# A change to a kernel

A Trainium2 kernel in raw Bass. Each change is traced through the code before it is run; then its result is given, and at the end why.

## The inputs

From the reference program:

~~~python
kernel_name = 'mk_decoder_preln_d1_seqx_r8_86ae63'
~~~

The reference program's inputs, by name, type and shape:

~~~text
x: float32 [32, 128, 128]
ctx_1024: float32 [32, 128, 128]
mask_BxSxS2_ik0: int32 [32, 128, 128]
L0_attn_ln_g: float32 [128]
L0_attn_ln_b: float32 [128]
L0_attn_w_qkv: float32 [128, 384]
L0_attn_b_qkv: float32 [384]
L0_attn_w_rel: float32 [8, 16]
L0_attn_w_out: float32 [128, 128]
L0_attn_b_out: float32 [128]
L0_xattn_Wq: float32 [128, 128]
L0_xattn_bq: float32 [128]
L0_xattn_Wk: float32 [128, 128]
L0_xattn_bk: float32 [128]
L0_xattn_Wv: float32 [128, 128]
L0_xattn_bv: float32 [128]
L0_xattn_Wo: float32 [128, 128]
L0_xattn_bo: float32 [128]
L0_ffn_w_gate: float32 [512, 128]
L0_ffn_w_up: float32 [512, 128]
L0_ffn_w_down: float32 [128, 512]
~~~

## The kernel

This version passes the check below. Parts that the changes do not touch are left out, as marked.

~~~python
from contextlib import ExitStack
import numpy as np
import concourse.bass as bass
from concourse import mybir
F32 = mybir.dt.float32
BF16 = mybir.dt.bfloat16
F16 = mybir.dt.float16
I32 = mybir.dt.int32
ALU = mybir.AluOpType
ACT = mybir.ActivationFunctionType
AX = mybir.AxisListType
B, S, D, H, HD, F = 32, 128, 128, 16, 8, 512
CH = 4
HC = H // CH
PARTS = 3
# ... lines 16 to 19 left out
M_ROWS = 2
# ... lines 21 to 24 left out
FRONT_S, A_S, B_S, FRONT_X, A_X, B_X, POST_X, FFN2 = 0, 2, 3, 4, 5, 6, 7, 8
CTX_T = 3
V_S = 1
LN_S = -1
DEPTH = 8
# ... lines 30 to 36 stand in the diff
X_CUTS = (0, 2, 8, B)
WARM = 4
STACK_LOADS = 3 * len(REL_PAIRS) + 2
class Seq:
    def __init__(self, turn, base):
        self.turn, self.base, self.parity = turn, base, base % 2
    def count(self, per=1, upto=None):
        return self.turn * (UNROLL * per) + (self.base * per + (per if upto is None else upto))
    def parity_count(self, per=1):
        return self.turn * (UNROLL // 2 * per) + (self.base // 2 + 1) * per
    def at(self):
        return bass.ds(self.turn * UNROLL + self.base, 1)
    def before(self, n):
        in_loop = not isinstance(self.turn, int)
        return Seq(self.turn, self.base - n) if in_loop or self.base >= n else None
# ... lines 52 to 54 left out
    def seq(self, lag):
        in_loop = not isinstance(self.turn, int)
        return Seq(self.turn, self.base - lag) if in_loop or 0 <= self.base - lag < B else None
def layer(nc, x, ctx, mask, w_self, w_cross, w_ffn, w_down, cols, w_out_s, w_out_x, bo_rows,
          rel_w, rel_const, scratch, scratch_rel, out):
    es = ExitStack()
    with es:
        def sb(name, shape, dt=F32):
            return es.enter_context(nc.sbuf_tensor(name, shape, dt))
# ... lines 64 to 66 left out
        w_qkv = {"S": sb("w_self_sb", [D, 3, D]), "X": sb("w_cross_sb", [D, 3, D])}
        w_o = {"S": sb("w_out_s_sb", [D, D]), "X": sb("w_out_x_sb", [D, D])}
# ... lines 69 to 72 left out
        shift = {"S": sb("shift_s", [S, D]), "X": sb("shift_x", [S, D])}
        qk_bias = {"S": sb("qk_bias_s", [D, 2]), "X": sb("qk_bias_x", [D, 2])}
        v_bias = sb("v_bias", [D, 2])
        v_bias_wide = sb("v_bias_wide", [D, 2, S])
        ident = sb("ident", [128, 128])
        ident_bf = sb("ident_bf", [128, 128], BF16)
# ... lines 79 to 87 left out
        half_gate = sb("half_gate", [D, 1])
        half_gate_up = sb("half_gate_up", [D, 2])
        ones_bf = sb("ones_bf", [128, 128], BF16)
        relw = sb("relw", [D, 2])
# ... lines 92 to 98 stand in the diff
        stack_k = {a: sb(f"stack_k_{a}", [128, 2, H * S], BF16) for a in "SX"}
        v_aug = {a: sb(f"v_aug_{a}", [S, 2, H // 2, 4, 16]) for a in "SX"}
        mask_bias = sb("mask_bias", [S, 2, S], BF16)
        stats = {k: sb(f"stats_{k}", [S, 6]) for k in "SXF"}
        mv = {k: sb(f"mv_{k}", [S, 2]) for k in "SXF"}
        veps = {k: sb(f"veps_{k}", [S, 1]) for k in "SXF"}
        rstd = {k: sb(f"rstd_{k}", [S, 1]) for k in "SXF"}
        xn = {k: sb(f"xn_{k}", [S, D]) for k in "SXF"}
        xnT = {k: sb(f"xnT_{k}", [D, 2, S]) for k in "SX"}
        qk = {a: sb(f"qk_{a}", [D, 2, S]) for a in "SX"}
# ... lines 109 to 117 stand in the diff
        oT = {a: sb(f"oT_{a}", [D, S]) for a in "SX"}
        amax_y = sb("amax_y", [S, 1])
        y_step = sb("y_step", [S, 1])
        y_inv = sb("y_inv", [S, 1])
# ... lines 122 to 135 left out
        hT = sb("hT", [128, CH, S], BF16)
        ps = [es.enter_context(nc.psum_tensor(f"bank{n}", [128, 512], F32)) for n in range(8)]
        bank_a, bank_b, bank_o = ps[0:2], ps[2:4], ps[4]
        bank_t, bank_s, bank_p = ps[5], ps[6], ps[7]
        def quarter(bank, n):
            return bank[:, n * 128:(n + 1) * 128]
# ... lines 142 to 149 stand in the diff
            "max_X max_hi_S max_hi_X max_lo_S max_lo_X maxT_ps_S maxT_ps_X maxT_S maxT_X max_in_S0 max_in_S1 "
            "max_in_X0 max_in_X1 score_b_S score_b_X exp_S exp_X av_S av_X o_raw_S o_raw_X o_ps_S o_ps_X "
            "inv_sum_S inv_sum_X o_norm_S o_norm_X oT_ps_S oT_ps_X oT_S oT_X proj_S proj_X res_S res_X res_F "
            "amax_y y_step y_inv y_q yT_ps yT gate_half y_step2 h_unit gate_up tanh h_gate h amax_h h_unit127 "
            "h_step h_inv h_scale down_scale h_q hT_ps hT down out_stored ffn_sums"
        ).split()
        sems = {n: sem("s_" + n) for n in names}
        def first_head(c):
            return H // 2 * (c // 2) + c % 2
# ... lines 159 to 170 left out
        def _(sp):
# ... lines 172 to 178 left out
            load(w_qkv["S"][:], w_self, "qkv_loaded")
# ... lines 180 to 184 left out
            load(w_qkv["X"][:], w_cross, "attn_loaded")
# ... lines 186 to 188 left out
            sp.wait_ge(sems["dve_const"], REL_SPLIT)
            sp.dma_start(scratch_rel.rearrange("o r t -> r o t"), rel_parts[:].rearrange("r o n t -> r (o n) t"))\
                .then_inc(sems["rel_out"], 16)
            sp.wait_ge(sems["pool_const"], ONES)
            for a in "SX":
                sp.dma_start(stack_k[a][A_ROWS[a]:A_ROWS[a] + M_ROWS, :, :].rearrange("r p (h t) -> r (p h) t", h=H),
                             ones_bf[0:M_ROWS, :].unsqueeze(1).to_broadcast([M_ROWS, 2 * H, S]))\
                    .then_inc(sems["stack_ready"], 16)
# ... lines 197 to 199 left out
            for q_part, k_parts in REL_PAIRS:
                rows = slice(row, row + k_parts * HD)
                row += k_parts * HD
                sp.dma_start(stack_k["S"][rows, :, :],
                             rel[0:k_parts].rearrange("o d n -> (o d) n").unsqueeze(1)
                             .to_broadcast([k_parts * HD, 2, H * S])).then_inc(sems["stack_ready"], 16)
                for p in range(2):
                    sp.dma_start(stack_q["S"][rows, p, :],
                                 rel[PARTS + q_part].unsqueeze(0).to_broadcast([k_parts, HD, H * S]))\
                        .then_inc(sems["stack_ready"], 16)
            def parts_out(a, b):
# ... lines 211 to 213 left out
                free = b.before(2) and value(sp, b.before(2).parity_count(16 * (1 + PARTS)))
                sp.wait_ge(sems["dve_const"], REL_SPLIT)
                sp.wait_ge(sems["part3_" + a], made)
                if free:
                    sp.wait_ge(sems[f"stack_in_{a}{b.parity}"], free)
                sp.dma_start(scratch[a][b.parity].rearrange("o r t -> r o t"),
                             qk_parts[a][:].rearrange("r o n t -> r (o n) t"))\
                    .then_inc(sems["parts_out_" + a], 16)
            def stack_in(a, b):
# ... lines 223 to 225 left out
                free = b.before(2) and value(sp, b.before(2).count(CH))
                sp.wait_ge(sems["dve_const"], REL_SPLIT)
                sp.wait_ge(sems["parts_out_" + a], there)
                if free:
                    sp.wait_ge(sems["score_b_" + a], free)
                parts = scratch[a][b.parity].rearrange("o (d h) t -> o d (h t)", d=HD)
                sp.dma_start(stack_q[a][0:QK_ROWS, b.parity, :],
                             parts[0:PARTS].rearrange("o d n -> (o d) n").unsqueeze(1)
                             .to_broadcast([PARTS * HD, PARTS, H * S]))\
                    .then_inc(sems[f"stack_in_{a}{b.parity}"], 16)
                for n in range(PARTS):
                    sp.dma_start(stack_k[a][PARTS * HD * n:PARTS * HD * (n + 1), b.parity, :],
                                 parts[PARTS:].rearrange("o d n -> d o n"))\
                        .then_inc(sems[f"stack_in_{a}{b.parity}"], 16)
            def max_in(a, b):
# ... lines 241 to 243 left out
                free = b.before(2) and value(sp, b.before(2).count(CH))
                sp.wait_ge(sems["dve_const"], REL_SPLIT)
                sp.wait_ge(sems["maxT_" + a], made)
                if free:
                    sp.wait_ge(sems["score_b_" + a], free)
                r = A_ROWS[a]
                sp.dma_start(stack_q[a][r:r + M_ROWS, b.parity, :], neg_maxT[a][:])\
                    .then_inc(sems[f"max_in_{a}{b.parity}"], 16)
            def ctx_load(b):
                if not b:
                    return
# ... lines 255 to 262 stand in the diff
                    return
                if b.before(2):
                    free = value(sp, b.before(2).count())
                    sp.wait_ge(sems["dve_const"], REL_SPLIT)
                    sp.wait_ge(sems["mask_bias"], free)
                sp.dma_start(mask_in[:, b.parity, :], mask[b.at(), :, :].rearrange("b s t -> (b s) t"))\
                    .then_inc(sems[f"mask_loaded{b.parity}"], 16)
            def store(b):
# ... lines 271 to 273 left out
                sp.wait_ge(sems["dve_const"], REL_SPLIT)
                sp.wait_ge(sems["res_F"], made)
                sp.dma_start(out[b.at(), :, :].rearrange("b s d -> (b s) d"),
                             x_all[:, b.at(), :].rearrange("s b d -> s (b d)")).then_inc(sems["out_stored"], 16)
            def step(st):
# ... lines 279 to 290 stand in the diff
            sp.wait_ge(sems["out_stored"], 16 * B)
        @block.gpsimd
        def _(pool):
            n = 0
            def const(instruction):
                nonlocal n
                instruction.then_inc(sems["pool_const"], 1)
                n += 1
                pool.wait_ge(sems["pool_const"], n)
            const(pool.memset(ones[:], 1.0))
            const(pool.memset(ones_bf[:], 1.0))
            assert n == ONES
            for t in (ident, ident_bf, ident_h):
                const(pool.memset(t[:], 0.0))
                const(pool.affine_select(out=t[:], in_=t[:], compare_op=ALU.not_equal, fill=1.0, base=0,
                                         pattern=[[-1, 128]], channel_multiplier=1))
            const(pool.memset(round16[:], ROUND16))
            const(pool.memset(minus_round16[:], -ROUND16))
            const(pool.memset(minus_half[:], -0.5))
# ... lines 310 to 315 stand in the diff
                    return
                scale, offset = (1.0 + EPS, EPS * EPS) if k == "S" else (1.0, EPS)
                made = value(pool, b.count())
                pool.wait_ge(sems["dve_const"], REL_SPLIT)
# ... lines 320 to 326 left out
            def add_shift(a, b):
# ... lines 328 to 330 left out
                xb = x_all[:, b.at(), :].rearrange("s b d -> s (b d)")
# ... lines 332 to 347 left out
            def max_parts(a, b):
                if not b:
                    return
                taken = value(pool, b.count(CH))
                free = b.before(1) and value(pool, b.before(1).count())
                pool.wait_ge(sems["dve_const"], REL_SPLIT)
# ... lines 354 to 362 stand in the diff
                    return
                there = value(pool, b.parity_count(16))
                free = b.before(2) and value(pool, b.before(2).count(CH))
                pool.wait_ge(sems["dve_const"], REL_SPLIT)
                pool.wait_ge(sems[f"mask_loaded{b.parity}"], there)
                if free:
                    pool.wait_ge(sems["score_b_X"], free)
                pool.tensor_scalar(mask_bias[:, b.parity, :],
                                   mask_in[:, b.parity, :],
# ... lines 372 to 386 left out
            def step(st):
                if st.base == POST_X:
                    pool.wait_ge(sems["ffn_const"], FFN_CONST)
                max_parts("X", st.seq(B_X))
# ... lines 391 to 398 left out
                rest("S", st.seq(FRONT_S))
                part3("S", st.seq(FRONT_S))
# ... lines 401 to 403 left out
            pool.wait_ge(sems["dve_const"], DVE_CONST)
# ... lines 405 to 407 left out
        def _(act):
            act.wait_ge(sems["pool_const"], POOL_CONST)
            act.wait_ge(sems["dve_const"], DVE_CONST)
            def exp(a, st, b, c):
# ... lines 412 to 428 stand in the diff
                if not b:
                    return
                act.wait_ge(sems["av_" + a], b.count(CH))
                if a == "S":
                    if st.seq(POST_X):
                        act.wait_ge(sems["o_ps_X"], st.seq(POST_X).count())
                    elif st.seq(B_S + 1):
                        act.wait_ge(sems["o_ps_S"], st.seq(B_S + 1).count())
                else:
                    if st.seq(B_S + 1):
                        act.wait_ge(sems["o_ps_S"], st.seq(B_S + 1).count())
                    elif st.seq(POST_X + 1):
                        act.wait_ge(sems["o_ps_X"], st.seq(POST_X + 1).count())
                copy(o_raw[:].rearrange("p c s -> p (c s)"), bank_o[:, 0:256]).then_inc(sems["o_raw_" + a], 1)
            def xnT_out(a, st, b):
                if not b:
# ... lines 445 to 464 stand in the diff
                act.wait_ge(sems["qk_ps_" + a], b.count())
                if a == "S" and st.seq(V_S):
                    act.wait_ge(sems["v_ps_S"], st.seq(V_S).count())
                if b.before(1):
                    act.wait_ge(sems["rest_" + a], b.before(1).count())
                for m, name in enumerate(("q_", "k_")):
                    act.activation(qk[a][:, m, :], quarter(bank_p, m), ACT.Identity,
                                   bias=qk_bias[a][:, m:m + 1]).then_inc(sems[name + a], 1)
            def part1(a, b):
# ... lines 474 to 478 left out
                copy(qk_parts[a][:, :, 0, :], qk[a][:]).then_inc(sems["part1_" + a], 1)
            def part2(a, b):
# ... lines 481 to 483 left out
                copy(qk_parts[a][:, :, 1, :], qk_rest[a][:]).then_inc(sems["part2_" + a], 1)
# ... lines 485 to 492 left out
            def v_out(a, st, b):
# ... lines 494 to 496 left out
                if b.before(2):
                    act.wait_ge(sems["av_" + a], b.before(2).count(CH))
                copy(v_aug[a][:, b.parity, :, 0:4:3, 0:HD],
                     quarter(bank_p, 3 if a == "X" else 2).rearrange("s (j u d) -> s j u d", u=2, d=HD))\
                         .then_inc(sems["v_" + a], 1)
            def yT_out(st, b):
# ... lines 503 to 507 left out
                act.activation(yT[:], half_words.bitcast(F16), ACT.Identity, bias=minus_round16[:, 0:1])\
                    .then_inc(sems["yT"], 1)
            def maxT_out(a, b):
# ... lines 511 to 513 left out
                if b.before(1) is not None:
                    act.wait_ge(sems[f"max_in_{a}{b.before(1).parity}"], b.before(1).parity_count(16))
                copy(neg_maxT[a][:], half_words.bitcast(BF16)[0:M_ROWS * H, :]).then_inc(sems["maxT_" + a], 1)
            def oT_out(a, st, b):
# ... lines 518 to 524 left out
                copy(oT[a][:], quarter(bank_s, 1)).then_inc(sems["oT_" + a], 1)
# ... lines 526 to 542 left out
            def step(st):
                tanh(st.seq(FFN2))
                o_raw_out("X", st, st.seq(POST_X))
                exp("S", st, st.seq(B_S), 0)
                exp("S", st, st.seq(B_S), 1)
                maxT_out("X", st.seq(B_X))
                exp("S", st, st.seq(B_S), 2)
                xnT_out("X", st, st.seq(FRONT_X))
                v_out("X", st, st.seq(A_X))
                exp("S", st, st.seq(B_S), 3)
                oT_out("X", st, st.seq(POST_X))
                quantise_h(st.seq(FFN2))
                qk_out("X", st, st.seq(FRONT_X))
# ... lines 556 to 562 stand in the diff
                qk_out("S", st, st.seq(FRONT_S))
                part1("S", st.seq(FRONT_S))
                maxT_out("S", st.seq(A_S))
                exp("X", st, st.seq(B_X), 1)
                v_out("S", st, st.seq(V_S))
                part2("S", st.seq(FRONT_S))
                oT_out("S", st, st.seq(B_S))
                yT_out(st, st.seq(POST_X))
                exp("X", st, st.seq(B_X), 2)
                exp("X", st, st.seq(B_X), 3)
            run(act, step)
        @block.vector
        def _(dve):
            n = 0
            def const(instruction):
                nonlocal n
                instruction.then_inc(sems["dve_const"], 1)
                n += 1
                dve.wait_ge(sems["dve_const"], n)
            def x_of(b):
                return x_all[:, b.at(), :].rearrange("s b d -> s (b d)")
            def ln_stats(k, b, ready):
                if not b:
                    return
                if ready:
                    made = value(dve, b.count())
                    dve.wait_ge(sems["dve_const"], REL_SPLIT)
                    dve.wait_ge(sems[ready], made)
                dve.bn_stats(stats[k][:], x_of(b)).then_inc(sems["stats_" + k], 1)
            def ln_moments(k, b):
# ... lines 593 to 595 left out
                free = b.before(1) and value(dve, b.before(1).count())
                dve.wait_ge(sems["dve_const"], REL_SPLIT)
                dve.wait_ge(sems["stats_" + k], made)
                if free:
                    dve.wait_ge(sems["veps_" + k], free)
                dve.bn_aggr(mv[k][:], stats[k][:]).then_inc(sems["mv_" + k], 1)
            def normalise(k, b):
# ... lines 603 to 607 left out
                dve.tensor_scalar(xn[k][:], x_of(b), mv[k][:, 0:1], rstd[k][:, 0:1],
                                  ALU.subtract, ALU.mult).then_inc(sems["xn_" + k], 1)
            dve.wait_ge(sems["rel_loaded"], 16 * 2)
            const(dve.tensor_scalar(relc[:, 0, :], relc[:, 0, :], relw[:, 0:1], None, ALU.mult))
            const(dve.scalar_tensor_tensor(relc[:, 0, :], relc[:, 2, :], relw[:, 1:2], relc[:, 0, :],
                                           ALU.mult, ALU.add))
            const(dve.tensor_copy(rel_parts[:, :, 0, :], relc[:, 0:2, :]))
            const(dve.tensor_tensor(rel_rest[:], relc[:, 0:2, :], rel_parts[:, :, 0, :], ALU.subtract))
            const(dve.tensor_copy(rel_parts[:, :, 1, :], rel_rest[:]))
            const(dve.tensor_tensor(rel_parts[:, :, 2, :], rel_rest[:], rel_parts[:, :, 1, :], ALU.subtract))
# ... lines 618 to 623 left out
            dve.wait_ge(sems["pool_const"], ONES)
            dve.wait_ge(sems["pe_const"], PE_SUMS)
            for m, s in ((0, scale), (1, 1.0)):
                const(dve.tensor_scalar(qk_bias["S"][:, m:m + 1], bank_s[:, m:m + 1], col[:, 2 + m:3 + m], s,
                                        ALU.add, ALU.mult))
                const(dve.tensor_scalar(qk_bias["X"][:, m:m + 1], col[:, 5 + m:6 + m], s, None, ALU.mult))
            const(dve.tensor_tensor(v_bias[:, 0:1], bank_s[:, 2:3], col[:, 4:5], ALU.add))
            const(dve.tensor_copy(v_bias[:, 1:2], col[:, 7:8]))
            for m in range(2):
                const(dve.tensor_scalar(v_bias_wide[:, m, :], ones[:], v_bias[:, m:m + 1], None, ALU.mult))
            assert n == V_BIAS
            normalise("S", Seq(0, 0))
            const(dve.tensor_scalar(w_qkv["S"][:], w_qkv["S"][:], col[:, 0:1], None, ALU.mult))
            dve.wait_ge(sems["attn_loaded"], 16 * 4)
            for a in "SX":
                const(dve.tensor_scalar(w_qkv[a][:, 0, :], w_qkv[a][:, 0, :], scale, None, ALU.mult))
            dve.wait_ge(sems["pe_const"], PE_CONST)
            for m, a in ((0, "S"), (1, "X")):
                const(dve.tensor_tensor(shift[a][:], quarter(bank_t, m), bo[:, m, :], ALU.add))
# ... lines 643 to 669 left out
            def row_max(a, b, c):
                if not b:
                    return
                dve.wait_ge(sems["score_a_" + a], b.count(CH, c + 1))
# ... lines 674 to 676 left out
                dve.tensor_reduce(neg_max[a][:, first_head(c):first_head(c) + 2 * HC - 1:2],
                                  bank_a[c % 2][:, :].rearrange("i (h j) -> i h j", h=HC),
                                  AX.X, ALU.max, negate=True).then_inc(sems["max_" + a], 1)
            def attend_sums(a, b):
                if not b:
                    return
                o = bank_t[:, 0:256].rearrange("s (h e) -> s h e", h=H)
# ... lines 684 to 695 left out
            def residual(a, b):
# ... lines 697 to 700 left out
                dve.tensor_tensor(x_of(b), quarter(bank_s, 2), x_of(b), ALU.add).then_inc(sems["res_" + a], 1)
# ... lines 702 to 777 left out
            def step(st):
# ... lines 779 to 810 left out
                attend_sums("S", st.seq(B_S))
                y_inverse(st.seq(POST_X))
                attend_norm("S", st.seq(B_S))
# ... lines 814 to 818 left out
                residual("S", st.seq(B_S))
            run(dve, step)
        @block.tensor
        def _(pe):
            pe.wait_ge(sems["qkv_loaded"], 16 * 2)
            for m in range(3):
                pe.matmul(bank_s[:, m:m + 1], w_qkv["S"][:, m, :], col[:, 1:2], start=True, stop=True)\
                    .then_inc(sems["pe_const"], 1)
            pe.wait_ge(sems["attn_loaded"], 16 * 4)
            pe.wait_ge(sems["dve_const"], V_BIAS)
            for m, a in ((0, "S"), (1, "X")):
                pe.matmul(quarter(bank_t, m), v_bias_wide[:, m, :], w_o[a][:], start=True, stop=True)\
                    .then_inc(sems["pe_const"], 1)
            pe.wait_ge(sems["pool_const"], POOL_CONST)
            pe.wait_ge(sems["dve_const"], DVE_CONST)
# ... lines 834 to 836 left out
            def head(c, hh):
                h = first_head(c) + 2 * hh
                return slice(h * S, (h + 1) * S)
            def part_of_bank(hh):
                return slice(hh * S, (hh + 1) * S)
            def keep_warm(bank):
                for _ in range(WARM):
                    pe.matmul(bank[:, :], ident_bf[:], ident_bf[:].unsqueeze(1).to_broadcast([S, HC, S]),
                              start=True, stop=True)
            def scores_a(a, st, b, c):
                if not b:
                    return
                p, bank = b.parity, bank_a[c % 2]
                if c >= 2:
                    pe.wait_ge(sems["max_" + a], b.count(CH, c - 1))
                elif a == "S":
                    if st.seq(A_X + 1):
                        pe.wait_ge(sems["max_X"], st.seq(A_X + 1).count(CH, c + 3))
                    elif st.seq(A_S + 1):
                        pe.wait_ge(sems["max_S"], st.seq(A_S + 1).count(CH, c + 3))
                else:
                    if st.seq(A_S):
                        pe.wait_ge(sems["max_S"], st.seq(A_S).count(CH, c + 3))
                    elif st.seq(A_X + 1):
                        pe.wait_ge(sems["max_X"], st.seq(A_X + 1).count(CH, c + 3))
                if c == 0:
                    if st.base == A_S:
                        pe.wait_ge(sems["stack_ready"], 16 * STACK_LOADS)
                    pe.wait_ge(sems[f"stack_in_{a}{b.parity}"], b.parity_count(16 * (1 + PARTS)))
                    if a == "X":
                        pe.wait_ge(sems["mask_bias"], b.count())
                masked = a == "X"
                if masked:
                    pe.matmul(bank[:, :], ident_bf[:], mask_bias[:, p, :].unsqueeze(1).to_broadcast([S, HC, S]),
                              start=True, stop=False)
                rows = slice(0, A_ROWS[a])
                for hh in range(HC):
                    last = pe.matmul(bank[:, part_of_bank(hh)], stack_q[a][rows, p, head(c, hh)],
                                     stack_k[a][rows, p, head(c, hh)], start=not masked,
                                     stop=not masked or hh == HC - 1)
                last.then_inc(sems["score_a_" + a], 1)
            def scores_b(a, st, b, c):
                if not b:
                    return
                p, bank = b.parity, bank_b[c % 2]
                if c >= 2:
                    pe.wait_ge(sems["exp_" + a], b.count(CH, c - 1))
                elif a == "S":
                    if st.seq(B_X + 1):
                        pe.wait_ge(sems["exp_X"], st.seq(B_X + 1).count(CH, c + 3))
                    elif st.seq(B_S + 1):
                        pe.wait_ge(sems["exp_S"], st.seq(B_S + 1).count(CH, c + 3))
                else:
                    if st.seq(B_S):
                        pe.wait_ge(sems["exp_S"], st.seq(B_S).count(CH, c + 3))
                    elif st.seq(B_X + 1):
                        pe.wait_ge(sems["exp_X"], st.seq(B_X + 1).count(CH, c + 3))
                if c == 0 and a == "S" and st.base < POST_X:
                    keep_warm(bank)
                if c == 0:
                    pe.wait_ge(sems[f"max_in_{a}{b.parity}"], b.parity_count(16))
                masked = a == "X"
                if masked:
                    pe.matmul(bank[:, :], mask_bias[:, p, :], ident_bf[:].unsqueeze(1).to_broadcast([S, HC, S]),
                              start=True, stop=False)
                rows = slice(0, A_ROWS[a] + M_ROWS)
                for hh in range(HC):
                    last = pe.matmul(bank[:, part_of_bank(hh)], stack_k[a][rows, p, head(c, hh)],
                                     stack_q[a][rows, p, head(c, hh)], start=not masked,
                                     stop=not masked or hh == HC - 1)
                last.then_inc(sems["score_b_" + a], 1)
            def attend(a, st, b, c):
                if not b:
                    return
                pe.wait_ge(sems["exp_" + a], b.count(CH, c + 1))
                if c == 0:
                    pe.wait_ge(sems["v_" + a], b.count())
                    if a == "S":
                        if st.seq(POST_X):
                            pe.wait_ge(sems["o_raw_X"], st.seq(POST_X).count())
                        elif st.seq(B_S + 1):
                            pe.wait_ge(sems["o_raw_S"], st.seq(B_S + 1).count())
                    else:
                        if st.seq(B_S):
                            pe.wait_ge(sems["o_raw_S"], st.seq(B_S).count())
                        elif st.seq(B_X + 1):
                            pe.wait_ge(sems["o_raw_X"], st.seq(B_X + 1).count())
                for hh in range(HC):
# ... lines 925 to 931 stand in the diff
                if not b:
                    return
                pe.wait_ge(sems["o_raw_" + a], b.count())
                if a == "X" and st.seq(POST_X + 1):
                    pe.wait_ge(sems["h_gate"], st.seq(POST_X + 1).count())
                elif a == "X":
                    pe.wait_ge(sems["o_norm_S"], st.seq(B_S + 1).count())
                elif st.seq(FFN2):
                    pe.wait_ge(sems["res_F"], st.seq(FFN2).count())
                elif st.seq(POST_X):
                    pe.wait_ge(sems["o_norm_X"], st.seq(POST_X).count())
                elif b.before(1):
                    pe.wait_ge(sems["o_norm_S"], b.before(1).count())
                for half in range(2):
                    last = pe.transpose(quarter(bank_t, half), o_raw[:, half, :], ident[:])
                last.then_inc(sems["o_ps_" + a], 1)
            def max_transposed(a, st, b):
                if not b:
                    return
                pe.wait_ge(sems["max_lo_" + a], b.count())
                if a == "X" and st.seq(B_S + 1):
# ... lines 953 to 967 stand in the diff
                elif st.seq(B_X):
                    pe.wait_ge(sems["maxT_X"], st.seq(B_X).count())
                elif st.seq(B_S + 1):
                    pe.wait_ge(sems["res_S"], st.seq(B_S + 1).count())
                elif st.seq(A_S + 1):
# ... lines 973 to 985 stand in the diff
                if st.seq(POST_X + 1):
                    pe.wait_ge(sems["h"], st.seq(POST_X + 1).count())
# ... lines 988 to 993 stand in the diff
                    pe.wait_ge(sems["xn_X"], x_b.count())
                    pe.transpose(quarter(bank_p, 0), xn["X"][:], ident[:]).then_inc(sems["xnT_ps_X"], 1)
            def project_s(st, b, v_b):
                if st.seq(FRONT_X):
                    pe.wait_ge(sems["k_X"], st.seq(FRONT_X).count())
                elif st.seq(V_S + 1):
                    pe.wait_ge(sems["v_S"], st.seq(V_S + 1).count())
                elif st.seq(FRONT_S + 1):
                    pe.wait_ge(sems["k_S"], st.seq(FRONT_S + 1).count())
                if b:
                    pe.wait_ge(sems["xnT_S"], b.count())
                    for m in range(2):
                        last = pe.matmul(quarter(bank_p, m), w_qkv["S"][:, m, :], xnT["S"][:, b.parity, :],
                                         start=True, stop=True)
                    last.then_inc(sems["qk_ps_S"], 1)
                if v_b:
                    pe.matmul(quarter(bank_p, 2), xnT["S"][:, v_b.parity, :], w_qkv["S"][:, 2, :],
                              start=True, stop=True).then_inc(sems["v_ps_S"], 1)
            def project_x(st, b):
# ... lines 1013 to 1019 stand in the diff
                pe.matmul(quarter(bank_p, 1), w_qkv["X"][:, 1, :], ctxT[:, b.parity, :], start=True, stop=True)\
                    .then_inc(sems["qk_ps_X"], 1)
            def on_transposed_x(st, b):
# ... lines 1023 to 1025 left out
                if st.seq(B_X):
                    pe.wait_ge(sems["maxT_X"], st.seq(B_X).count())
                elif b.before(1):
                    pe.wait_ge(sems["yT"], b.before(1).count())
                pe.transpose(quarter(bank_s, 1), o_norm["X"][:].rearrange("s h d -> s (h d)"), ident[:])\
                    .then_inc(sems["oT_ps_X"], 1)
            def on_s_and_y_transposed(st, o_b, y_b):
                if not (o_b or y_b):
# ... lines 1034 to 1042 stand in the diff
                    pe.transpose(quarter(bank_s, 1), o_norm["S"][:].rearrange("s h d -> s (h d)"), ident[:])\
                        .then_inc(sems["oT_ps_S"], 1)
                if y_b:
                    pe.wait_ge(sems["y_q"], y_b.count())
                    pe.transpose(half_words.bitcast(F16), y_q[:], ident_h[:]).then_inc(sems["yT_ps"], 1)
            def project_out(a, st, b):
# ... lines 1049 to 1053 left out
                pe.matmul(quarter(bank_s, 2), oT[a][:], w_o[a][:], start=True, stop=True)\
                    .then_inc(sems["proj_" + a], 1)
            def gate_up(st, b):
# ... lines 1057 to 1059 left out
                if st.seq(B_S):
                    pe.wait_ge(sems["o_norm_S"], st.seq(B_S).count())
                elif st.seq(FFN2):
# ... lines 1063 to 1065 left out
                elif st.seq(FRONT_X):
                    pe.wait_ge(sems["k_X"], st.seq(FRONT_X).count())
                elif st.seq(A_X):
# ... lines 1069 to 1073 left out
            def h_transposed(st, b):
                if not b:
                    return
                pe.wait_ge(sems["h_q"], b.count())
                if st.seq(POST_X):
                    pe.wait_ge(sems["o_norm_X"], st.seq(POST_X).count())
                out16 = bank_t[:, 0:256].bitcast(F16)
                for c in range(CH):
                    last = pe.transpose(out16[:, c * 128:(c + 1) * 128], h_q[:, c * 128:(c + 1) * 128], ident_h[:])
                last.then_inc(sems["hT_ps"], 1)
            def down(st, b):
# ... lines 1085 to 1087 left out
                for c in range(CH):
                    last = pe.matmul(bank_t[:, 256:384], hT[:, c, :], w_tern[:, 2, c * 128:(c + 1) * 128],
                                     start=c == 0, stop=c == CH - 1)
                last.then_inc(sems["down"], 1)
            def step(st):
                a_s, b_s, a_x, b_x = (st.seq(lag) for lag in (A_S, B_S, A_X, B_X))
                front_s, front_x, post_x, ffn2 = (st.seq(lag) for lag in (FRONT_S, FRONT_X, POST_X, FFN2))
                if st.base == 1:
                    weight_sums()
                if st.base == B_S:
# ... lines 1098 to 1100 left out
                attend("X", st, post_x, 3)
                scores_b("S", st, b_s, 0)
                max_transposed("X", st, b_x)
                scores_b("S", st, b_s, 1)
                o_transposed("X", st, post_x)
                scores_a("S", st, a_s, 0)
# ... lines 1107 to 1130 stand in the diff
                scores_a("X", st, a_x, 2)
                on_s_and_y_transposed(st, b_s, post_x)
                scores_b("X", st, b_x, 3)
                scores_a("X", st, a_x, 3)
                gate_up(st, post_x)
                project_out("S", st, b_s)
                attend("X", st, b_x, 0)
                attend("X", st, b_x, 1)
                attend("X", st, b_x, 2)
            run(pe, step)
_OUT = ((B, S, D), "float32")
def _layout(i):
    a = {k: np.asarray(v) for k, v in i.items()}
    by_d = np.arange(D).reshape(H, HD).T.reshape(-1)
    w = a["L0_attn_w_qkv"].reshape(D, 3, D)
    w_self = np.stack([w[:, 0][:, by_d], w[:, 1][:, by_d], w[:, 2]], 1)
    w_cross = np.stack([a["L0_xattn_Wq"].T[:, by_d], a["L0_xattn_Wk"].T[:, by_d], a["L0_xattn_Wv"].T], 1)
# ... lines 1148 to 1152 left out
    w_down = a["L0_ffn_w_down"].reshape(D, CH, 128).transpose(2, 1, 0).reshape(128, CH * D)
    w_rel = a["L0_attn_w_rel"]
    rel_w = np.stack([w_rel, w_rel.reshape(HD // 2, 2, H)[:, ::-1].reshape(HD, H)], 2).reshape(D, 2)
    pos = np.arange(S)[None, :]
    freq = np.exp(np.arange(0, HD, 2) * (-np.log(10000.0) / HD))[:, None]
    sin, cos = np.sin(pos * freq), np.cos(pos * freq)
    c1 = np.stack([cos, cos], 1).reshape(HD, S)
# ... lines 1160 to 1166 stand in the diff
def kernel(**inputs):
    import concourse.bacc as bacc
    from concourse.bass_utils import run_bass_kernel_spmd
    nc = bacc.Bacc("TRN2", target_bir_lowering=False, num_devices=1)
# ... lines 1171 to 1173 left out
    scratch = {a: [nc.dram_tensor(f"scratch_{a}{p}", (2 * PARTS, D, S), BF16).ap() for p in range(2)]
               for a in "SX"}
# ... lines 1176 to 1180 left out
~~~

## The check

Each version is built for the chip and then run in the instruction-level simulator with its race detector on. The run must end, and the outputs must be finite and agree with the reference within bounds. A version can fail by a data race, a semaphore race, a deadlock, NaN or inf, wrong values, a read of memory that it has not written, or a refusal by the build. The simulator fills memory that was never written with NaN and refuses most reads of bytes that still belong to an earlier tile.

## Change 1, to the kernel above

~~~diff
--- before.py
+++ after.py
@@ -30,7 +30,7 @@
 UNROLL = 4
 LOOP_FROM, LOOP_TO = 10, 30
 CONST_COLS = 8
-ONES, POOL_CONST = 2, 15
+ONES, POOL_CONST = 2, 17
 REL_SPLIT, V_BIAS, DVE_CONST = 6, 14, 19
 ABS_SUM, MEAN_W, FFN_CONST = 1, 2, 15
 PE_SUMS, PE_CONST = 3, 5
@@ -92,7 +92,6 @@
         relc = sb("relc", [D, 3, S])
         rel_rest = sb("rel_rest", [D, 2, S])
         rel_parts = sb("rel_parts", [D, 2, PARTS, S], BF16)
-        ctx_in = sb("ctx_in", [S, 2, D])
         mask_in = sb("mask_in", [S, 2, S], I32)
         ctxT = sb("ctxT", [D, 2, S])
         stack_q = {a: sb(f"stack_q_{a}", [128, 2, H * S], BF16) for a in "SX"}
@@ -109,9 +108,9 @@
         qk_rest = {a: sb(f"qk_rest_{a}", [D, 2, S]) for a in "SX"}
         qk_parts = {a: sb(f"qk_parts_{a}", [D, 2, PARTS, S], BF16) for a in "SX"}
         neg_max = {a: sb(f"neg_max_{a}", [S, H]) for a in "SX"}
-        neg_max_parts = {a: sb(f"neg_max_parts_{a}", [S, M_ROWS, H], BF16) for a in "SX"}
+        neg_max_parts = {a: sb(f"neg_max_parts_{a}", [S, 128], BF16) for a in "SX"}
         neg_maxT = {a: sb(f"neg_maxT_{a}", [M_ROWS * H, S], BF16) for a in "SX"}
-        probs = sb("probs", [S, CH, HC * S])
+        probs = {a: sb(f"probs_{a}", [S, CH, HC * S]) for a in "SX"}
         o_raw = sb("o_raw", [128, 2, S])
         inv_sum = {a: sb(f"inv_sum_{a}", [S, H]) for a in "SX"}
         o_norm = {a: sb(f"o_norm_{a}", [S, H, HD]) for a in "SX"}
@@ -142,8 +141,8 @@
         half_words = bank_s[:, 384:448]
         names = (
             "rel_loaded qkv_loaded attn_loaded ffn_loaded x_loaded0 x_loaded1 x_loaded2 ffn_const rel_out "
-            "mask_loaded0 mask_loaded1 ctx_loaded0 ctx_loaded1 pool_const dve_const pe_const stack_ready ctxT_ps "
-            "ctxT_ready stats_S stats_X stats_F mv_S mv_X mv_F veps_S veps_X veps_F rstd_S rstd_X rstd_F xn_S "
+            "mask_loaded0 mask_loaded1 ctx_loaded0 ctx_loaded1 pool_const dve_const pe_const stack_ready "
+            "stats_S stats_X stats_F mv_S mv_X mv_F veps_S veps_X veps_F rstd_S rstd_X rstd_F xn_S "
             "xn_X xn_F shifted_S shifted_X xnT_ps_S xnT_ps_X xnT_S xnT_X qk_ps_S qk_ps_X v_ps_S v_ps_X q_S q_X "
             "k_S k_X v_S v_X part1_S part1_X rest_S rest_X part2_S part2_X part3_S part3_X parts_out_S "
             "parts_out_X stack_in_S0 stack_in_S1 stack_in_X0 stack_in_X1 mask_bias score_a_S score_a_X max_S "
@@ -255,8 +254,8 @@
                 if b.before(2):
                     free = value(sp, b.before(2).count())
                     sp.wait_ge(sems["dve_const"], REL_SPLIT)
-                    sp.wait_ge(sems["ctxT_ps"], free)
-                sp.dma_start(ctx_in[:, b.parity, :], ctx[b.at(), :, :].rearrange("b s d -> (b s) d"))\
+                    sp.wait_ge(sems["v_ps_X"], free)
+                sp.dma_start(ctxT[:, b.parity, :], ctx[b.at(), :, :].rearrange("b d s -> (b d) s"))\
                     .then_inc(sems[f"ctx_loaded{b.parity}"], 16)
             def mask_load(b):
                 if not b:
@@ -279,12 +278,12 @@
                 if st.base == 2:
                     load_x(2)
                 max_in("X", st.seq(B_X))
-                ctx_load(st.seq(CTX_T - 1))
                 stack_in("S", st.seq(FRONT_S + 1))
                 store(st.seq(FFN2))
                 parts_out("X", st.seq(FRONT_X))
                 max_in("S", st.seq(A_S))
                 mask_load(st.seq(A_X - 1))
+                ctx_load(st.seq(CTX_T))
                 parts_out("S", st.seq(FRONT_S))
                 stack_in("X", st.seq(FRONT_X))
             run(sp, step)
@@ -310,6 +309,7 @@
             for a in "SX":
                 const(pool.memset(v_aug[a][:], 0.0))
                 const(pool.memset(v_aug[a][:, :, :, 0:4:3, HD:HD + 1], 1.0))
+                const(pool.memset(neg_max_parts[a][:], 0.0))
             assert n == POOL_CONST
             def rstd_of(k, b):
                 if not b:
@@ -354,9 +354,9 @@
                 pool.wait_ge(sems["max_" + a], taken)
                 if free:
                     pool.wait_ge(sems["maxT_ps_" + a], free)
-                pool.tensor_copy(neg_max_parts[a][:, 0, :], neg_max[a][:]).then_inc(sems["max_hi_" + a], 1)
+                pool.tensor_copy(neg_max_parts[a][:, 0:H], neg_max[a][:]).then_inc(sems["max_hi_" + a], 1)
                 pool.wait_ge(sems["max_hi_" + a], b.count())
-                pool.tensor_tensor(neg_max_parts[a][:, 1, :], neg_max[a][:], neg_max_parts[a][:, 0, :],
+                pool.tensor_tensor(neg_max_parts[a][:, H:2 * H], neg_max[a][:], neg_max_parts[a][:, 0:H],
                                    ALU.subtract).then_inc(sems["max_lo_" + a], 1)
             def mask_to_bias(b):
                 if not b:
@@ -412,17 +412,9 @@
                 if not b:
                     return
                 act.wait_ge(sems["score_b_" + a], b.count(CH, c + 1))
-                if a == "S":
-                    if st.seq(POST_X):
-                        act.wait_ge(sems["av_X"], st.seq(POST_X).count(CH, c + 1))
-                    elif st.seq(B_S + 1):
-                        act.wait_ge(sems["av_S"], st.seq(B_S + 1).count(CH, c + 1))
-                else:
-                    if st.seq(B_S):
-                        act.wait_ge(sems["av_S"], st.seq(B_S).count(CH, c + 1))
-                    elif st.seq(B_X + 1):
-                        act.wait_ge(sems["av_X"], st.seq(B_X + 1).count(CH, c + 1))
-                act.activation(probs[:, c, :], bank_b[c % 2][:, :], ACT.Exp).then_inc(sems["exp_" + a], 1)
+                if b.before(1):
+                    act.wait_ge(sems["av_" + a], b.before(1).count(CH, c + 1))
+                act.activation(probs[a][:, c, :], bank_b[c % 2][:, :], ACT.Exp).then_inc(sems["exp_" + a], 1)
             def copy(out_ap, in_ap):
                 return act.activation(out_ap, in_ap, ACT.Copy)
             def o_raw_out(a, st, b):
@@ -445,20 +437,11 @@
                     return
                 if a == "X" and st.seq(A_X):
                     act.wait_ge(sems["v_ps_X"], st.seq(A_X).count())
-                if a == "S" and st.seq(CTX_T):
-                    act.wait_ge(sems["ctxT_ps"], st.seq(CTX_T).count())
                 act.wait_ge(sems["xnT_ps_" + a], b.count())
                 if b.before(2):
                     act.wait_ge(sems["v_ps_S" if a == "S" else "qk_ps_X"], b.before(2).count())
                 copy(xnT[a][:, b.parity, :], quarter(bank_s if a == "S" else bank_p, 0))\
                     .then_inc(sems["xnT_" + a], 1)
-            def ctxT_out(st, b):
-                if not b:
-                    return
-                act.wait_ge(sems["ctxT_ps"], b.count())
-                if b.before(2):
-                    act.wait_ge(sems["v_ps_X"], b.before(2).count())
-                copy(ctxT[:, b.parity, :], quarter(bank_s, 1)).then_inc(sems["ctxT_ready"], 1)
             def qk_out(a, st, b):
                 if not b:
                     return
@@ -556,7 +539,6 @@
                 part1("X", st.seq(FRONT_X))
                 hT_out(st.seq(FFN2))
                 xnT_out("S", st, st.seq(FRONT_S))
-                ctxT_out(st, st.seq(CTX_T))
                 o_raw_out("S", st, st.seq(B_S))
                 part2("X", st.seq(FRONT_X))
                 exp("X", st, st.seq(B_X), 0)
@@ -925,7 +907,7 @@
                     half, u = divmod(c, 2)
                     v = v_aug[a][:, b.parity, HC * half + hh, 2 * u:2 * u + 2, :].rearrange("s b e -> s (b e)")
                     last = pe.matmul(bank_o[32 * hh:32 * hh + 32, half * S:(half + 1) * S], v,
-                                     probs[:, c, part_of_bank(hh)], start=u == 0, stop=u == 1,
+                                     probs[a][:, c, part_of_bank(hh)], start=u == 0, stop=u == 1,
                                      skip_group_check=True)
                 last.then_inc(sems["av_" + a], 1)
             def o_transposed(a, st, b):
@@ -953,15 +935,12 @@
                     pe.wait_ge(sems["res_S"], st.seq(B_S + 1).count())
                 elif a == "X":
                     pe.wait_ge(sems["yT"], st.seq(POST_X + 1).count())
-                elif st.seq(CTX_T):
-                    pe.wait_ge(sems["ctxT_ready"], st.seq(CTX_T).count())
-                else:
+                elif st.seq(FRONT_S):
                     pe.wait_ge(sems["xnT_S"], st.seq(FRONT_S).count())
-                pe.transpose(half_words.bitcast(BF16)[0:M_ROWS * H, :],
-                             neg_max_parts[a][:].rearrange("s m h -> s (m h)"), ident_bf[:])\
+                pe.transpose(half_words.bitcast(BF16), neg_max_parts[a][:], ident_bf[:])\
                                  .then_inc(sems["maxT_ps_" + a], 1)
-            def inputs_transposed(st, x_b, ctx_b):
-                if not (x_b or ctx_b):
+            def xn_s_transposed(st, x_b):
+                if not x_b:
                     return
                 if st.seq(POST_X):
                     pe.wait_ge(sems["res_X"], st.seq(POST_X).count())
@@ -973,13 +952,8 @@
                     pe.wait_ge(sems["maxT_S"], st.seq(A_S + 1).count())
                 elif st.seq(FRONT_S + 1):
                     pe.wait_ge(sems["xnT_S"], st.seq(FRONT_S + 1).count())
-                if x_b:
-                    pe.wait_ge(sems["xn_S"], x_b.count())
-                    pe.transpose(quarter(bank_s, 0), xn["S"][:], ident[:]).then_inc(sems["xnT_ps_S"], 1)
-                if ctx_b:
-                    pe.wait_ge(sems[f"ctx_loaded{ctx_b.parity}"], ctx_b.parity_count(16))
-                    pe.transpose(quarter(bank_s, 1), ctx_in[:, ctx_b.parity, :], ident[:])\
-                        .then_inc(sems["ctxT_ps"], 1)
+                pe.wait_ge(sems["xn_S"], x_b.count())
+                pe.transpose(quarter(bank_s, 0), xn["S"][:], ident[:]).then_inc(sems["xnT_ps_S"], 1)
             def xn_x_and_v_x(st, x_b, v_b):
                 if not (x_b or v_b):
                     return
@@ -988,6 +962,7 @@
                 else:
                     pe.wait_ge(sems["v_S"], st.seq(V_S + 1).count())
                 if v_b:
+                    pe.wait_ge(sems[f"ctx_loaded{v_b.parity}"], v_b.parity_count(16))
                     pe.matmul(quarter(bank_p, 3), ctxT[:, v_b.parity, :], w_qkv["X"][:, 2, :],
                               start=True, stop=True).then_inc(sems["v_ps_X"], 1)
                 if x_b:
@@ -1013,7 +988,7 @@
                 if not b:
                     return
                 pe.wait_ge(sems["xnT_X"], b.count())
-                pe.wait_ge(sems["ctxT_ready"], b.count())
+                pe.wait_ge(sems[f"ctx_loaded{b.parity}"], b.parity_count(16))
                 if st.seq(A_X):
                     pe.wait_ge(sems["v_X"], st.seq(A_X).count())
                 pe.matmul(quarter(bank_p, 0), w_qkv["X"][:, 0, :], xnT["X"][:, b.parity, :], start=True, stop=True)
@@ -1034,9 +1009,7 @@
                     return
                 if st.seq(A_S):
                     pe.wait_ge(sems["maxT_S"], st.seq(A_S).count())
-                elif st.seq(CTX_T):
-                    pe.wait_ge(sems["ctxT_ready"], st.seq(CTX_T).count())
-                else:
+                elif st.seq(POST_X):
                     pe.wait_ge(sems["res_X"], st.seq(POST_X).count())
                 if o_b:
                     pe.wait_ge(sems["o_norm_S"], o_b.count())
@@ -1107,24 +1080,22 @@
                 scores_a("S", st, a_s, 1)
                 scores_b("S", st, b_s, 2)
                 xn_x_and_v_x(st, front_x, a_x)
-                attend("S", st, b_s, 0)
                 scores_b("S", st, b_s, 3)
-                attend("S", st, b_s, 1)
                 on_transposed_x(st, post_x)
                 project_x(st, front_x)
-                attend("S", st, b_s, 2)
+                scores_a("S", st, a_s, 2)
                 project_out("X", st, post_x)
-                scores_a("S", st, a_s, 2)
-                attend("S", st, b_s, 3)
-                inputs_transposed(st, front_s, st.seq(CTX_T))
-                h_transposed(st, ffn2)
+                xn_s_transposed(st, front_s)
+                for c in range(CH):
+                    attend("S", st, b_s, c)
                 scores_a("S", st, a_s, 3)
                 scores_a("X", st, a_x, 0)
+                h_transposed(st, ffn2)
                 scores_b("X", st, b_x, 0)
+                scores_b("X", st, b_x, 1)
+                o_transposed("S", st, b_s)
                 down(st, ffn2)
                 project_s(st, front_s, st.seq(V_S))
-                scores_b("X", st, b_x, 1)
-                o_transposed("S", st, b_s)
                 scores_a("X", st, a_x, 1)
                 max_transposed("S", st, a_s)
                 scores_b("X", st, b_x, 2)
@@ -1160,7 +1131,7 @@
     c2 = np.stack([sin, -sin], 1).reshape(HD, S)
     table = np.stack([sin, cos], 1).reshape(HD, S)
     rel_const = np.repeat(np.stack([c1, table, c2], 1), H, 0).astype(np.float32)
-    named = {"x": a["x"], "ctx": a["ctx_1024"], "mask": a["mask_BxSxS2_ik0"], "w_self": w_self, "w_cross": w_cross,
+    named = {"x": a["x"], "ctx": a["ctx_1024"].transpose(0, 2, 1), "mask": a["mask_BxSxS2_ik0"], "w_self": w_self, "w_cross": w_cross,
              "w_ffn": w_ffn, "w_down": w_down, "cols": cols, "w_out_s": a["L0_attn_w_out"],
              "w_out_x": a["L0_xattn_Wo"].T, "bo_rows": bo_rows, "rel_w": rel_w, "rel_const": rel_const}
     return {k: np.ascontiguousarray(v) for k, v in named.items()}
~~~

### Trace

1. Hunks in order.
- `POOL_CONST` 15 to 17.
- `ctx_in` dropped.
- `neg_max_parts[a]` becomes [S,128] BF16; `probs` becomes one buffer per `a`.
- Semaphores `ctxT_ps` and `ctxT_ready` dropped.
- `ctx_load` now writes `ctxT` and waits on `v_ps_X`; its place in the SP step moves and its lag becomes `CTX_T`.
- Two Pool memsets are added; `max_parts` uses columns 0:16 and 16:32.
- `exp` gets a new wait and writes `probs[a]`.
- `xnT_out` loses a wait; `ctxT_out` goes.
- `attend` reads `probs[a]`.
- `max_transposed` gets a different wait and a [128,128] output in `bank_s`.
- `inputs_transposed` becomes `xn_s_transposed`.
- `xn_x_and_v_x` and `project_x` wait on `ctx_loaded`.
- `on_s_and_y_transposed` gets another fallback wait.
- The PE step is reordered: `attend S`, `scores_a S 2`, `h_transposed`, `scores_b X 1`, `o_transposed S`, `down`, `project_s`.
- The host transposes `ctx`.

2. `POOL_CONST`. Constants counted: 2 ones, 3×2 identities, 2 rounding constants, `minus_half` and 2×2 for `v_aug` make 15. Two memsets of `neg_max_parts` make 17, which matches `assert n == POOL_CONST`.

3. `ctxT`. Host `ctx` is now (B, D, S), and `"b d s -> (b d) s"` gives [128,128] for a slot of `ctxT` [D,2,S], F32 to F32, which is legal. Who orders the reads? `project_x` and the V matmul both wait on `ctx_loaded{parity}` with `parity_count(16)`. The overwrite of batch b-2 waits on `v_ps_X`. The lags are `FRONT_X` 4 and `A_X` 5, so the K read comes one step before the V read on PE, and the Trainium skill's TensorE page says matmuls complete in program order. The V increment therefore covers both.

4. Can SP's `ctx_load` stall the ring? At step st it loads b = st-3 and waits for V of st-5, which PE does in step st inside `xn_x_and_v_x`. Before that, PE step st needs `stack_in_S` of st-2 (SP step st-1) and `max_in_S` of st-3 (SP step st-1). `stack_in X` of step st, issued after the load, feeds `scores_a X` of step st+1. No cycle appears here.

5. `probs[a]`. `exp` for b waits on `av_` of `b.before(1)` at c+1, which is the last reader of the same chunk of the same buffer. The read in `attend` waits on `exp_` at c+1. `bank_b` stays guarded in `scores_b`. Closed.

6. `neg_max_parts`. The memset fills all 128 columns before `max_parts` on the same engine, with a wait after each constant. `half_words.bitcast(BF16)` is 64 words, so 128 BF16 columns on 128 partitions, matching input and `ident_bf`. Only rows 0 to 31 are read by `maxT_out`. Legal.

7. `max_transposed("S")` at steps 32 and 33 has no `FRONT_S`, so no wait on `xnT_S`. Does the DVE `residual("X")` still read `bank_s`? It waits on `max_lo_S`, which follows all four `row_max` of S. In the ordinary steps `scores_a S 3` is issued after the PE wait on `res_X`, so DVE must have the residual ahead of `row_max` 3; VectorE is a strict FIFO by the Trainium skill's PSUM page. The residual is therefore ahead. The DVE step list itself is left out, but the inference does not need it.

8. `on_s_and_y_transposed`. `A_S` holds for steps 2 to 33, and from step 34 to 38 `POST_X` gives `res_X`. Covered.

9. PE reorder, `attend S`. All four chunks now come after `scores_b S 3`. ACT's `exp S` 0 to 3 wait for no `av_S` of this step, so PE can issue the scores without the `attend S` calls. `h_transposed` after `scores_a X 0`: ACT's `hT_out` waits for it, and PE needs `o_raw_S` (after `hT_out` on ACT) only in `o_transposed S`, later. No cycle there.

10. PE reorder, `o_transposed S` against `down`. The new order is
`scores_b("X", st, b_x, 1)`, `o_transposed("S", st, b_s)`, `down(st, ffn2)`.
The body of `o_transposed` is printed and its wait chain is not in the diff. For `a == "S"` the first two branches fail, and the third is `elif st.seq(FFN2): pe.wait_ge(sems["res_F"], st.seq(FFN2).count())`. Which batch is that? `FFN2` = 8, the same batch as `ffn2` passed to `down` in the same step.

11. First trips. Steps 3 to 7: `st.seq(FFN2)` is None; step 7 uses `o_norm_X` of batch 0, which is made by DVE from `o_ps_X`, issued earlier in the step. These run. Step 8: `b_s` is batch 5 and `st.seq(FFN2)` is batch 0, count 1. PE waits for `res_F` >= 1.

12. Can `res_F` reach 1 without `down`? The incrementing line is left out. `store` waits on `res_F` and then sends `x_all` of that batch to `out`, so `res_F` marks the finished layer output, including the FFN down projection. That projection is formed only in `bank_t[:, 256:384]` by `down`, signalled by `last.then_inc(sems["down"], 1)`. For batch 0, `down` stands behind the blocked `o_transposed` on the same in-order queue. So PE waits on DVE and DVE waits on a matmul that PE has not issued. Before the change `down` stood ahead of `o_transposed S`, so the same wait was satisfiable.

13. Is there any escape through an earlier increment? `res_F` is used with `count()` of one per batch, and at step 8 batch 0 is the first. No earlier batch exists to raise it. The middle trip (the loop, steps 10 on) would have the same shape, since in the loop `st.seq(FFN2)` always holds.

14. Weighing. Steps 3 to 9 leave no fault in the printed lines. The cycle of steps 10 to 13 is met at step 8 on every schedule: `o_transposed S` waits for `res_F` of batch 0, whose `down` is issued behind it. The forecast is a hang.

Verdict before the run: it deadlocks (chance of passing: 4 in 100).

### Result

The version deadlocked.

~~~text
DeadlockException: Deadlock detected!
simulate(): machine quiescent with 17 timeline(s) still parked — deadlock:
  Core 0: PE waits for DVE, DVE waits for PE.
  The program has branches, so an instruction said to be still to come may never run.
  Core 0: PE is stuck at I-5944 (Matmult, kernel.py:928): s_res_F (Sem201) is 0 and must be >= 1. DVE I-3794 (TensorScalarPtr, kernel.py:758) would add 1, but comes 1 instruction after I-3793, where DVE is stuck; 15 more instructions would add to it.
  Core 0: DVE is stuck at I-3793 (EventSemaphore, just before kernel.py:758): s_down (Sem224) is 0 and must be >= 1. PE I-5950 (Matmult, kernel.py:1062) would add 1, but comes 5 instructions after I-5944, where PE is stuck; 15 more instructions would add to it.
  Core 0: PL is stuck at I-1152 (EventSemaphore, just before kernel.py:339): s_part1_S (Sem148) is 8 and must be >= 9. ACT I-2268 (Activation, kernel.p
~~~

## Trying a fix

Step 10 of the trace found this cycle, and step 12 closed it. PE's I-5944 is the transpose in `o_transposed`, needing `s_res_F` >= 1; DVE's I-3793 needs `s_down` >= 1, which I-5950, five instructions behind I-5944, would supply. `down` must come first.

~~~diff
--- before.py
+++ after.py
@@ -1094,6 +1094,6 @@
                 scores_b("X", st, b_x, 0)
                 scores_b("X", st, b_x, 1)
+                down(st, ffn2)
                 o_transposed("S", st, b_s)
-                down(st, ffn2)
                 project_s(st, front_s, st.seq(V_S))
                 scores_a("X", st, a_x, 1)
~~~

`down` needs `h_transposed` and ACT's `hT_out`, both reachable before `o_transposed`, so `res_F` can rise before PE waits for it. The wait itself stays and still protects `bank_t`. `project_s` now follows `o_transposed`, but its results go to ACT's later `qk_out`, so no new cycle appears. No count or space changes. The remaining risk is a fault in the probabilities, context or maximum paths that the early hang hid, or in left-out waits. Chance of passing: 88 in 100.

The patched version passed the check.

The run confirms that moving `down` ahead of `o_transposed` ends the deadlock in the simulator; the patched version was not run on a chip. The patch cures the fault and gives up only the change's order of those two calls. Directly after `h_transposed` is another place for `down`, untried. "its results go to ACT's later `qk_out`" is incomplete: the V result goes to `v_out`. That `down` needs only `hT_out` besides rests on left-out waits.

## Why change 1 failed

The deciding rule comes from the code together with the Trainium skill's PSUM page: matmuls start and complete in program order, and the VectorE queue is strict FIFO, so neither engine can pass its wait.

Before the change `down(st, ffn2)` stood ahead of `o_transposed("S", st, b_s)`, so the awaited `res_F` could always be raised. The pass shows that `project_s` may stay behind `o_transposed`. A chip would hang too, since both waits are real semaphore waits.

The trace in hindsight. The forecast of the trace was right, and for the real cause; steps 10 to 13 decided it.

Step 9 has a false word: PE needs `o_raw_S` "only in `o_transposed S`, later". `attend("X", st, b_x, 0)` also waits on `o_raw_S` of `B_S`. That is later still, so the conclusion stands.

Step 12 rested on a left-out line for the increment of `res_F`, inferred from `store`. The message settles it: DVE adds to `s_res_F` just after waiting on `s_down`. Step 7 inferred the unprinted DVE order from the waits: with `row_max` 3 ahead of the residual, the kernel before the change would hang at the same wait on `res_X`, and it passed. The patched version keeps the changes of steps 2 to 9, and its pass bears out their closings in the simulator.

To carry over. When calls are reordered within one engine's queue, read every wait inside the call moved ahead, and check whether the awaited count needs, directly or through other engines, an instruction that now stands behind that wait.
